# Expert gate of the MoE stage split between ScalarE and VectorE, with a half folded into w3 and a wait added before the pad scatter

A Trainium2 kernel in raw Bass, reviewed for correctness before it was run.

## The reference

~~~python
import numpy as np
import jax
import jax.numpy as jnp
def _softmax(x, axis=-1):
    return jax.nn.softmax(x, axis=axis)
def _gelu(x):
    return jax.nn.gelu(x, approximate=True)
def _silu(x):
    return jax.nn.silu(x)
def _sigmoid(x):
    return jax.nn.sigmoid(x)
def _layernorm(x, axis=-1, eps=1e-05):
    m = jnp.mean(x, axis=axis, keepdims=True)
    v = jnp.var(x, axis=axis, keepdims=True)
    return (x - m) / jnp.sqrt(v + eps)
def _scatter_add(tgt, idx, src, axis=0):
    return tgt.at[idx].add(src)
def _segment_sum(src, seg, n):
    return jax.ops.segment_sum(src, seg, n)
kernel_name = 'mk_adj_ffn_d1_adj_r2_904bc1'
def setup_inputs(seed: int=0):
    np.random.seed(seed)
    _w = jnp.asarray
    def _rec_inputs():
        import jax
        import jax.numpy as jnp
        _gk = jax.random.key(seed)
        x = -0.0002928 + 1 * jax.random.normal(jax.random.fold_in(_gk, 1), (128, 128, 128), jnp.float32)
        _a = jax.random.bernoulli(jax.random.fold_in(_gk, 2), 0.0625, (128, 128, 128))
        adj = _a
        return (x, adj)
    x, adj = _rec_inputs()
    def _L0_gnn_setup():
        import jax, jax.numpy as jnp
        import numpy as np
        B, L, CIN, COUT, HEADS = (8, 1024, 128, 128, 4)
        HD = COUT // HEADS
        NEG_SLOPE = 0.2
        key = jax.random.key(seed)
        k1, k2, k3, k4, k5 = jax.random.split(key, 5)
        x = jax.random.normal(k1, (B, L, CIN), dtype=jnp.float32)
        adj_mask = jax.random.randint(k2, (B, L, L), 0, 2) > 0
        W = jax.random.normal(k3, (COUT, CIN), dtype=jnp.float32) * (1.0 / np.sqrt(CIN))
        att_src = jax.random.normal(k4, (1, HEADS, 1, HD), dtype=jnp.float32) * 0.1
        att_dst = jax.random.normal(k5, (1, HEADS, 1, HD), dtype=jnp.float32) * 0.1
        return {'x': x, 'adj_mask': adj_mask, 'W': W, 'att_src': att_src, 'att_dst': att_dst}
    _L0_gnn_all = _L0_gnn_setup()
    _L0_gnn_in = {k: v for k, v in _L0_gnn_all.items() if k in ('W', 'att_src', 'att_dst')}
    del _L0_gnn_all
    def _L0_ffn_setup():
        import jax, jax.numpy as jnp
        import numpy as np
        B, T, C = (64, 192, 128)
        NH, NKV = (4, 2)
        HD = C // NH
        NREP = NH // NKV
        NE, TOPK = (8, 2)
        HID = int(8 / 3 * C)
        EPS_RMS = 1e-06
        def _rope_tables(t_len):
            inv_freq = 1.0 / 10000.0 ** (np.arange(0, HD, 2, dtype=np.float32) / HD)
            t = np.arange(t_len, dtype=np.float32)
            freqs = np.outer(t, inv_freq)
            emb = np.concatenate([freqs, freqs], axis=-1)
            return (jnp.asarray(np.cos(emb)), jnp.asarray(np.sin(emb)))
        def _rotate_half(x):
            h = x.shape[-1] // 2
            return jnp.concatenate([-x[..., h:], x[..., :h]], axis=-1)
        def _rmsnorm(v, w):
            return v * jax.lax.rsqrt(jnp.mean(v * v, axis=-1, keepdims=True) + EPS_RMS) * w
        key = jax.random.key(seed)
        ks = jax.random.split(key, 10)
        s = lambda k, shape: jax.random.normal(k, shape, jnp.float32) * 0.02
        return {'x': jax.random.normal(ks[0], (B, T, C), jnp.float32), 'ln1_w': jnp.ones((C,), jnp.float32), 'ln2_w': jnp.ones((C,), jnp.float32), 'wq': s(ks[1], (NH * HD, C)), 'wk': s(ks[2], (NKV * HD, C)), 'wv': s(ks[3], (NKV * HD, C)), 'wo': s(ks[4], (C, C)), 'router_w': s(ks[5], (NE, C)), 'w1': s(ks[6], (NE, HID, C)), 'w2': s(ks[7], (NE, C, HID)), 'w3': s(ks[8], (NE, HID, C))}
    _L0_ffn_all = _L0_ffn_setup()
    _L0_ffn_in = {k: v for k, v in _L0_ffn_all.items() if k in ('ln1_w', 'ln2_w', 'wq', 'wk', 'wv', 'wo', 'router_w', 'w1', 'w2', 'w3')}
    del _L0_ffn_all
    return {'x': x, 'adj': adj, 'L0_gnn_W': _L0_gnn_in['W'], 'L0_gnn_att_src': _L0_gnn_in['att_src'], 'L0_gnn_att_dst': _L0_gnn_in['att_dst'], 'L0_ffn_ln1_w': _L0_ffn_in['ln1_w'], 'L0_ffn_ln2_w': _L0_ffn_in['ln2_w'], 'L0_ffn_wq': _L0_ffn_in['wq'], 'L0_ffn_wk': _L0_ffn_in['wk'], 'L0_ffn_wv': _L0_ffn_in['wv'], 'L0_ffn_wo': _L0_ffn_in['wo'], 'L0_ffn_router_w': _L0_ffn_in['router_w'], 'L0_ffn_w1': _L0_ffn_in['w1'], 'L0_ffn_w2': _L0_ffn_in['w2'], 'L0_ffn_w3': _L0_ffn_in['w3']}
def reference(x, adj, L0_gnn_W, L0_gnn_att_src, L0_gnn_att_dst, L0_ffn_ln1_w, L0_ffn_ln2_w, L0_ffn_wq, L0_ffn_wk, L0_ffn_wv, L0_ffn_wo, L0_ffn_router_w, L0_ffn_w1, L0_ffn_w2, L0_ffn_w3):
    import jax
    import jax.numpy as jnp
    def _L0_gnn_ref(x, adj_mask, W, att_src, att_dst):
        import jax, jax.numpy as jnp
        import numpy as np
        B, L, CIN, COUT, HEADS = (8, 1024, 128, 128, 4)
        HD = COUT // HEADS
        NEG_SLOPE = 0.2
        Bb, Ll, _ = x.shape
        h = jnp.einsum('blc,oc->blo', x, W).reshape(Bb, Ll, HEADS, HD).transpose(0, 2, 1, 3)
        a_src = jnp.sum(h * att_src, axis=-1, keepdims=True)
        a_dst = jnp.sum(h * att_dst, axis=-1, keepdims=True)
        e = a_src + jnp.swapaxes(a_dst, 2, 3)
        e = jnp.where(e >= 0, e, NEG_SLOPE * e)
        fill = jnp.finfo(e.dtype).min
        e = jnp.where(adj_mask[:, None, :, :], e, fill)
        alpha = jax.nn.softmax(e, axis=-1)
        out = jnp.einsum('bhij,bhjd->bhid', alpha, h)
        return out.transpose(0, 2, 1, 3).reshape(Bb, Ll, COUT)
    def _L0_ffn_ref(x, ln1_w, ln2_w, wq, wk, wv, wo, router_w, w1, w2, w3):
        import jax, jax.numpy as jnp
        import numpy as np
        B, T, C = (64, 192, 128)
        NH, NKV = (4, 2)
        HD = C // NH
        NREP = NH // NKV
        NE, TOPK = (8, 2)
        HID = int(8 / 3 * C)
        EPS_RMS = 1e-06
        def _rope_tables(t_len):
            inv_freq = 1.0 / 10000.0 ** (np.arange(0, HD, 2, dtype=np.float32) / HD)
            t = np.arange(t_len, dtype=np.float32)
            freqs = np.outer(t, inv_freq)
            emb = np.concatenate([freqs, freqs], axis=-1)
            return (jnp.asarray(np.cos(emb)), jnp.asarray(np.sin(emb)))
        def _rotate_half(x):
            h = x.shape[-1] // 2
            return jnp.concatenate([-x[..., h:], x[..., :h]], axis=-1)
        def _rmsnorm(v, w):
            return v * jax.lax.rsqrt(jnp.mean(v * v, axis=-1, keepdims=True) + EPS_RMS) * w
        Bx, Tx, Cx = x.shape
        h = _rmsnorm(x, ln1_w)
        q = (h @ wq.T).reshape(Bx, Tx, NH, HD).transpose(0, 2, 1, 3)
        k = (h @ wk.T).reshape(Bx, Tx, NKV, HD).transpose(0, 2, 1, 3)
        v = (h @ wv.T).reshape(Bx, Tx, NKV, HD).transpose(0, 2, 1, 3)
        cos, sin = _rope_tables(Tx)
        cos, sin = (cos[None, None], sin[None, None])
        q = q * cos + _rotate_half(q) * sin
        k = k * cos + _rotate_half(k) * sin
        k = jnp.repeat(k, NREP, axis=1)
        v = jnp.repeat(v, NREP, axis=1)
        scores = jnp.einsum('bhtd,bhsd->bhts', q, k) / jnp.sqrt(jnp.float32(HD))
        causal = jnp.tril(jnp.ones((Tx, Tx), dtype=bool))
        scores = jnp.where(causal[None, None], scores, jnp.float32(-1e+30))
        att = jax.nn.softmax(scores, axis=-1)
        y = jnp.einsum('bhts,bhsd->bhtd', att, v).transpose(0, 2, 1, 3).reshape(Bx, Tx, Cx)
        x = x + y @ wo.T
        flat = _rmsnorm(x, ln2_w).reshape(-1, Cx)
        probs = jax.nn.softmax(flat @ router_w.T, axis=-1)
        tp, ti = jax.lax.top_k(probs, TOPK)
        tp = tp / (jnp.sum(tp, axis=-1, keepdims=True) + 1e-09)
        weights = jnp.sum(tp[..., None] * jax.nn.one_hot(ti, NE, dtype=flat.dtype), axis=1)
        out = jnp.zeros_like(flat)
        for e in range(NE):
            hh = jax.nn.silu(flat @ w1[e].T) * (flat @ w3[e].T)
            out = out + weights[:, e:e + 1] * (hh @ w2[e].T)
        return x + out.reshape(Bx, Tx, Cx)
    x = x + _L0_gnn_ref(_layernorm(x, axis=-1), adj, L0_gnn_W, L0_gnn_att_src, L0_gnn_att_dst)
    x = x + _L0_ffn_ref(_layernorm(x, axis=-1), L0_ffn_ln1_w, L0_ffn_ln2_w, L0_ffn_wq, L0_ffn_wk, L0_ffn_wv, L0_ffn_wo, L0_ffn_router_w, L0_ffn_w1, L0_ffn_w2, L0_ffn_w3)
    return x
_drawn_inputs = setup_inputs
def setup_inputs(seed=0):
    import zlib
    import numpy as np
    out = dict(_drawn_inputs(seed))
    spreads = {'L0_ffn_ln1_w': (1.0, 0.6), 'L0_ffn_ln2_w': (1.0, 0.6)}
    factors = {'L0_ffn_wq': 8.0,
     'L0_ffn_wk': 8.0,
     'L0_ffn_wv': 8.0,
     'L0_ffn_wo': 8.0,
     'L0_ffn_router_w': 8.0,
     'L0_ffn_w1': 8.0,
     'L0_ffn_w2': 8.0,
     'L0_ffn_w3': 8.0}
    for name, (base, spread) in spreads.items():
        noise = np.random.default_rng([zlib.crc32(name.encode()), seed]).standard_normal(out[name].shape)
        drawn = base * np.exp(spread * noise) if base else spread * noise
        out[name] = jnp.asarray(drawn.astype(out[name].dtype))
    for name, factor in factors.items():
        out[name] = (out[name] * factor).astype(out[name].dtype)
    return out
~~~

## The kernel before

This version passed the check below.

Parts that the change does not touch are left out, as marked.

~~~python
from contextlib import ExitStack
import numpy as np
import concourse.bass as bass
from concourse import mybir
from concourse.alu_op_type import AluOpType as ALU
F32 = mybir.dt.float32
BF16 = mybir.dt.bfloat16
U8 = mybir.dt.uint8
U32 = mybir.dt.uint32
I32 = mybir.dt.int32
ACT = mybir.ActivationFunctionType
AX = mybir.AxisListType
B, L, C = 128, 128, 128
NH, HD = 4, 32
NE, HID = 8, 341
GB = 4
NG = B // GB
GW, HW = HD + 2, HD + 1
SKEW = HD - 1
HC = [(0, 128), (128, 128), (256, HID - 256)]
ROW = C + 2
REGION = B + 1
NT = 2 * B + NE
TOK = B * L
BIG = float(2.0 ** 100)
RING = 8
NT16 = 16
NW = NT // RING
EPS_LN, EPS_RMS, EPS_TOP = 1e-5, 1e-6, 1e-9
ROUTE = 28
ORDER = """E.x.0 T.yT E.l.0 G.xn G.h A.hN E.u.0 G.p1.0 T.wo E.x.1 G.p1.1 A.q E.u.1 G.o1.0 A.k E.t.0 T.ms A.kr E.x.2 A.kk E.l.2 E.l.6 E.d.0 G.v1.0 E.u.2 E.l.1
E.t.1 A.v G.o1.1 T.f E.x.3 A.s2.0 T.lg E.u.3 E.d.1 A.o2.0 E.l.7 A.s2.1 G.v1.1 A.v2.0 E.x.4 E.t.2 G.p1.2 A.s2.2 E.d.2 T.rank E.u.4 A.o2.1 E.l.3 E.t.3
G.o1.2 T.sc G.p1.3 E.x.5 A.s2.3 E.d.3 G.v1.2 A.v2.1 T.tab E.t.4 E.u.5 G.o1.3 A.o2.2 E.d.4 E.x.6 G.v1.3 A.v2.2 E.t.5 N.nx E.u.6 E.d.5 E.x.7 A.o2.3 M.na
E.l.5 E.t.6 E.u.7 E.d.6 E.t.7 A.v2.3 E.d.7 E.l.4""".split()
def tables():
    inv = (1.0 / 10000.0 ** (np.arange(0, HD, 2, dtype=np.float32) / HD)).astype(np.float32)
    fr = np.outer(np.arange(L, dtype=np.float32), inv)
    emb = np.concatenate([fr, fr], -1)
    cos, sin = np.cos(emb).T.astype(np.float32), np.sin(emb).T.astype(np.float32)
    sin = np.concatenate([-sin[:HD // 2], sin[HD // 2:]])
    cos, sin = np.tile(cos, (NH, 1)), np.tile(sin, (NH, 1))
    scale = np.float32(1.0) / np.sqrt(np.float32(HD))
    rope = np.stack([cos * scale, sin * scale, cos, sin], 1).astype(np.float32)
    p = np.arange(128, dtype=np.float32)
    small = np.zeros((128, 3 * NE + 1 + 2 * GB), np.float32)
    small[:, 0:NE] = np.arange(NE)
    small[:, NE:2 * NE] = np.arange(NE) * REGION * L
    small[:, 2 * NE] = p
    first = np.arange(2)[:, None] * TOK + np.arange(GB)[None] * L
    small[:, 3 * NE + 1:] = p[:, None] + first.reshape(1, -1) - GB * L
    e = np.arange(NE, dtype=np.float32)
    queue = np.zeros((1, 9 + NE * NE + NT16 * NE), np.float32)
# ... lines 53 to 58 left out
def gnn_moe_block(nc, x, adj, W, WT, att_src, att_dst, ln1, ln2, wq, wqr, wk, wkr, wv, wo, router,
                  w1, w3, w2, rope_h, ident_h, causal_h, before_h, small_h, queue_h, out):
    ctx = ExitStack()
    with ctx:
        def sb(name, shape, dt=F32):
            return ctx.enter_context(nc.sbuf_tensor(name, shape, dt))
        def sem(name):
            return ctx.enter_context(nc.semaphore(name))
        def two(name, shape, dt=F32):
            return [sb(f"{name}{i}", shape, dt) for i in range(2)]
        def dram(name, shape):
            return nc.dram_tensor(name, shape, F32, kind="Internal").ap()
# ... lines 71 to 129 left out
        pos, mp = sb("pos", [L, GB, NE]), sb("mp", [L, 2, GB, NE])
        runc = two("runc", [128, NE])
        dcur = two("dcur", [L, 2 * GB])
        slotf = sb("slotf", [L, 2 * GB])
        slot = two("slot", [L, 2 * GB], I32)
        padx = sb("padx", [L, 2 * NE, ROW])
        padi = sb("padi", [128, NE], I32)
        cnti, fulli = sb("cnti", [1, NE], I32), sb("fulli", [1, NE], I32)
        taken = two("taken", [1, NE + 1])
        avail, cum, ends = sb("avail", [1, NE]), sb("cum", [1, NE]), sb("ends", [1, NE, NE])
        past, hop = sb("past", [1, NT16, NE]), sb("hop", [1, NT16, NE])
        jump, hops, quota = sb("jump", [1, NE]), sb("hops", [1, NT16]), sb("quota", [1, NE])
        exf = sb("exf", [1, NT16])
        exi, tri = two("exi", [1, RING], I32), two("tri", [1, RING], I32)
        exl, trl = sb("exl", [1, NT16], I32), sb("trl", [1, NT16], I32)
        xt = [sb(f"xt{i}", [128, ROW]) for i in range(RING)]
        ys = [sb(f"ys{i}", [128, C]) for i in range(RING)]
        xT, sg, hu, hsT = two("xT", [C, 128]), two("sg", [128, HID]), two("hu", [128, HID]), two("hsT", [128, 3, 128])
        c_in = [[x1[i], z[i], y[i]] for i in range(2)]
        c_s, c_o = [xs[0], xs[1]], [bs[0], bs[1]]
        bank = [ctx.enter_context(nc.psum_tensor(f"bank{i}", [128, 512], F32)) for i in range(8)]
        g0, g2, a0, a1, t2, m0, m1, m2 = bank
        gp = [g0, g2]
        x_p, h1_p, h3_p, hs_p, y_p = m0, m0, m1, m2, m2
        names = """ld_c ld_w prep0 prep prep_ps half_ ready wscale xl0 xl1 al0 al1
        mask st_g mv_g ve_g rstd xn xnT_ps xnT hp_ps hE P_ps t u m1 e1 pT1_ps pT1 pv1 ri1 og x1
        st_a mv_a va norm_a z hN hT_ps hT proj qa qb qT ka kb kk kd kp vE s_ps m2 e2
        pT2_ps pT2 pv2 ri2 y yT_ps yT wo_ps x2 sq ve_t r3 fx fx1 fT_ps fT lg_ps route e8 onehot
        rank_ps base bst0 bst1 sc0 sc1 padst padsc tabw table
        tab last xtr xT h1 h3 htr sg hu hsT yp ys
        ci0 ci1 csum cnt_ cout ost0 ost1 turn_dve turn_pool turn_pe turn_sp""".split()
        names += [f"{n}{r}" for n in ("xq", "zs") for r in range(RING)]
        TABLE = 14
        S = {n: sem("s_" + n) for n in names}
        block = ctx.enter_context(nc.Block())
        def heads(ps, at, n):
            a = ps[:, 0:1]
            return bass.AP(a.tensor, a.offset + at, [a.ap[0], [128 + SKEW, NH], [1, n]])
        def late(v, k):
            return not isinstance(v, int) or v >= k
        def phase1(eng, steps):
            def body(g, p, on):
                shifted = {"M": steps(g + 1, 1 - p), "B": steps(g - 1, 1 - p)}
                now = steps(g, p)
                for step in ORDER:
                    stage, name, *j = step.split(".")
                    parts = shifted.get(stage, now)
                    if {"M": "G", "B": "T"}.get(stage, stage) in on and name in parts:
# ... lines 178 to 197 left out
        NCONST = 17 + 2 * NH
# ... lines 199 to 206 left out
        def _(sp):
# ... lines 208 to 220 left out
            def steps(g, p):
                def nx():
                    n, q = g + 1, 1 - p
                    if late(n, 2):
# ... lines 225 to 228 left out
                    if isinstance(n, int) and n == 1:
                        sp.dma_start(w1_s[:], w1).then_inc(S["ld_w"], 16)
                        sp.dma_start(w3_s[:], w3).then_inc(S["ld_w"], 16)
                        for c, (o, m) in enumerate(HC):
                            sp.dma_start(w2_s[0:m, :, c, :], w2[:, o:o + m, :].rearrange("e p c -> p e c")).then_inc(S["ld_w"], 16)
# ... lines 234 to 241 left out
                def load_tile(r):
                    w = g - 4
                    if r == 0 and is_last(w):
# ... lines 245 to 247 left out
                        for q in range(2):
                            sp.wait_ge(S[f"sc{q}"], 8 * 16 * NG // 2)
                    elif r == 0:
                        sp.wait_ge(S["table"], w + 1)
                        sp.wait_ge(S[f"sc{p}"], 64 * (w - p) + 128)
                        sp.wait_ge(S[f"sc{1 - p}"], 64 * (w + p) + 128)
                    if r == 0:
                        sp.sem_inc(S["turn_sp"], 1)
# ... lines 256 to 260 left out
            phase1(sp, steps)
            sp.wait_ge(S["bst0"], 16 * (NG // 2))
            sp.wait_ge(S["bst1"], 16 * (NG // 2))
            for r in range(RING):
                sp.wait_ge(S[f"zs{r}"], 16 * NT // RING)
# ... lines 266 to 278 left out
        def _(pool):
# ... lines 280 to 291 left out
            def steps(g, p):
                a, t = g - 1, g - 2
                def nx():
                    n, q = g + 1, 1 - p
                    pool.wait_ge(S[f"al{q}"], (n - q) * 8 + 16)
                    if late(n, 1):
                        pool.wait_ge(S["P_ps"], 4 * n)
                    pool.sem_inc(S["turn_pool"], 1)
                    pool.tensor_scalar(mask[:], adj8[q][:], BIG, -BIG, ALU.mult, ALU.add).then_inc(S["mask"], 1)
                    if late(n, 1):
                        pool.wait_ge(S["xn"], 4 * n)
                    pool.wait_ge(S["ve_g"], n + 1)
                    pool.tensor_tensor(rstd[:], ve_g[:], half[:, 0, :], ALU.pow).then_inc(S["rstd"], 1)
                def na():
                    pool.wait_ge(S["va"], a + 1)
                    if late(a, 1):
                        pool.wait_ge(S["hN"], 4 * a)
                    pool.tensor_tensor(rr[:], va[:], half[:], ALU.pow).then_inc(S["norm_a"], 1)
                def ms_():
# ... lines 311 to 317 left out
                    pool.wait_ge(S["x2"], t + 1)
                    pool.tensor_tensor(bs[p][:], x1[p][:], x2[:], ALU.add).then_inc(S["base"], 1)
                def v1(j):
                    pool.wait_ge(S["og"], 4 * g + j + 1)
                    if j == 0 and late(g, 2):
                        pool.wait_ge(S["hN"], 4 * (g - 1))
                        pool.wait_ge(S["base"], g - 1)
                    pool.tensor_tensor(x1[p][:, j, :], xs[p][:, j, :], og[:, j, :], ALU.add).then_inc(S["x1"], 1)
                def sc():
                    pool.wait_ge(S["route"], ROUTE * t + ROUTE)
                    pool.wait_ge(S["fx1"], t + 1)
                    pool.sem_inc(S["turn_pool"], 1)
                    for k in range(2):
                        for j in range(GB):
                            i = k * GB + j
                            pool.indirect_dma_start(routed, bass.IndirectOffsetOnAxis(slot[p][:, i:i + 1], 0),
                                                    fx[k][p][:, j, :], None).then_inc(S[f"sc{p}"], 16)
                    if isinstance(t, int) and t == NG - 1:
                        pool.wait_ge(S["tab"], 1)
                        for e in range(NE):
                            pool.indirect_dma_start(routed, bass.IndirectOffsetOnAxis(padi[:, e:e + 1], 0),
                                                    padx[:, e, :], None).then_inc(S["padsc"], 16)
                def scatter(r):
                    pool.wait_ge(S["ys"], (g - 4) * RING + r + 1)
                    pool.sem_inc(S["turn_pool"], 1)
                    pool.indirect_dma_start(parts, bass.IndirectOffsetOnAxis(xt[r][:, C:C + 1].bitcast(I32), 0),
                                            ys[r][:], None).then_inc(S[f"zs{r}"], 16)
                return {"nx": nx, "na": na, "ms": ms_, "v1": v1, "sc": sc, "d": scatter}
            phase1(pool, steps)
        @block.scalar
        def _(act):
            def steps(g, p):
                a, t = g - 1, g - 2
                def yT_():
                    act.wait_ge(S["yT_ps"], t + 1)
                    if late(t, 1):
                        act.wait_ge(S["wo_ps"], t)
                    act.activation(yT[:].rearrange("c b l -> c (b l)"), t2[:], ACT.Copy).then_inc(S["yT"], 1)
                def xn_():
                    act.wait_ge(S["xnT_ps"], g + 1)
                    if late(g, 1):
                        act.wait_ge(S["P_ps"], 4 * g)
                    act.activation(xnT[:].rearrange("c b l -> c (b l)"), g2[:], ACT.Copy).then_inc(S["xnT"], 1)
                def hN_():
                    act.wait_ge(S["hT_ps"], a + 1)
                    if late(a, 1):
                        act.wait_ge(S["proj"], 5 * a)
                    act.activation(hT[:].rearrange("c b l -> c (b l)"), a1[:], ACT.Copy).then_inc(S["hT"], 1)
                def h():
                    act.wait_ge(S["hp_ps"], g + 1)
# ... lines 368 to 370 left out
                    for i in range(2):
                        act.activation(hE[:, 2 * i:2 * i + 2, 0:NH * GW].rearrange("p b (h w) -> p b h w", w=GW)[:, :, :, 0:HD + 1],
                                       gp[i][:, 0:2 * NH * (HD + 1)].rearrange("p (b h w) -> p b h w", b=2, h=NH),
                                       ACT.Copy).then_inc(S["hE"], 1)
                def v():
                    act.wait_ge(S["proj"], 5 * a + 5)
                    if late(a, 1):
                        act.wait_ge(S["pv2"], 4 * a)
                    act.activation(vE[:, :, 0:NH * HW].rearrange("p b (h w) -> p b h w", w=HW)[:, :, :, 0:HD],
                                   a0[:].rearrange("p (b h w) -> p b h w", b=GB, h=NH), ACT.Copy).then_inc(S["vE"], 1)
                def kk_():
                    act.wait_ge(S["kk"], a + 1)
                    if late(a, 1):
                        act.wait_ge(S["s_ps"], 4 * a)
                    for h in (2, 3):
                        o = slice(h * HD, (h + 1) * HD)
                        act.activation(kbd[o, :, h, :], kk[o, :, :], ACT.Copy).then_inc(S["kp"], 1)
                def wo_():
                    act.wait_ge(S["x2"], t + 1)
# ... lines 390 to 395 left out
                def f_():
                    act.wait_ge(S["fT_ps"], t + 1)
                    if late(t, 1):
                        act.wait_ge(S["lg_ps"], t)
                    act.activation(fT[:].rearrange("c b l -> c (b l)"), t2[:], ACT.Copy).then_inc(S["fT"], 1)
                    if late(t, 2):
                        act.wait_ge(S[f"sc{p}"], 64 * (t - p))
                    for j in range(GB):
                        last = act.activation(fx[1][p][:, j, 0:C], x2[:, j, :], ACT.Copy, scale=r3[:, j:j + 1])
# ... lines 405 to 418 left out
                        act.wait_ge(S["pT2_ps"], 4 * a + j - 1)
                    for h in range(NH):
                        last = act.activation(p2[j % 2][:, h, :], a0[:, h * L:(h + 1) * L], ACT.Exp, bias=nm2[:, j, h:h + 1])
                    last.then_inc(S["e2"], 1)
                def out1(j):
                    act.wait_ge(S["pT1_ps"], 4 * g + j + 1)
                    if late(g, 1) or j >= 2:
                        act.wait_ge(S["pv1"], 4 * g + j - 1)
                    act.activation(pT1[j % 2][:].rearrange("c b l -> c (b l)"), g2[:], ACT.Copy).then_inc(S["pT1"], 1)
                def out2(j):
                    act.wait_ge(S["pT2_ps"], 4 * a + j + 1)
                    if late(a, 1) or j >= 2:
                        act.wait_ge(S["pv2"], 4 * a + j - 1)
                    act.activation(pT2[j % 2][:].rearrange("c b l -> c (b l)"), a1[:], ACT.Copy).then_inc(S["pT2"], 1)
                def rank():
                    if isinstance(g, int) and g == 2:
                        act.wait_ge(S["ld_w"], 16 * 5)
                        act.activation(w1_s[:], w1_s[:], ACT.Copy, scale=ln2c[:]).then_inc(S["wscale"], 1)
                        act.activation(w3_s[:], w3_s[:], ACT.Copy, scale=ln2c[:]).then_inc(S["wscale"], 1)
                k8 = (g - 4) * RING
                def gate(r):
                    act.wait_ge(S["h1"], k8 + r + 1)
                    if late(k8, 1) or r >= 2:
                        act.wait_ge(S["hu"], k8 + r - 1)
                    act.activation(sg[r % 2][:], h1_p[:, 0:HID], ACT.Silu).then_inc(S["sg"], 1)
                def out_h(r):
                    act.wait_ge(S["htr"], k8 + r + 1)
                    if late(k8, 1) or r >= 2:
                        act.wait_ge(S["yp"], k8 + r - 1)
                    act.activation(hsT[r % 2][:, 0:2, :].rearrange("p a b -> p (a b)"), hs_p[:, 0:256], ACT.Copy)
                    act.activation(hsT[r % 2][0:HC[2][1], 2, :], hs_p[0:HC[2][1], 256:384], ACT.Copy).then_inc(S["hsT"], 1)
                return {"yT": yT_, "xn": xn_, "hN": hN_, "h": h, "v": v, "kk": kk_, "wo": wo_, "f": f_, "lg": lg_, "rank": rank,
                        "p1": exp1, "s2": exp2, "o1": out1, "o2": out2, "u": gate, "t": out_h}
            act.wait_ge(S["ready"], 4)
            act.wait_ge(S["prep"], 1)
            phase1(act, steps)
            with act.Fori(0, NG // 2) as i:
                g = i * 2
                for p in range(2):
                    act.wait_ge(S["cout"], g + p + 1)
                    act.dma_start(out[bass.ds((g + p) * GB, GB)].rearrange("b l c -> l b c"), c_o[p][:]).then_inc(S[f"ost{p}"], 16)
            act.wait_ge(S["ost0"], 16 * (NG // 2))
            act.wait_ge(S["ost1"], 16 * (NG // 2))
        @block.vector
        def _(dve):
            dve.wait_ge(S["ld_c"], 16 * NCONST)
            dve.wait_ge(S["prep0"], 2)
            dve.memset(onesb[:], 1.0)
            dve.tensor_copy(identb[:], ident[:])
            dve.tensor_copy(causal[:], tmp_f[:, 0, :])
            dve.tensor_copy(before[:], tmp_f[:, 1, :])
            dve.tensor_copy(runc[1][:], region0)
            dve.tensor_copy(dcur[1][:], small[:, 3 * NE + 1:])
            dve.tensor_copy(taken[0][:], queue[:, 0:NE + 1])
            dve.tensor_copy(taken[1][:], queue[:, 0:NE + 1])
            dve.tensor_scalar(projw[:], projw[:], ln1c[:], None, ALU.mult)
            dve.tensor_scalar(wv_s[:], wv_s[:], ln1c[:], None, ALU.mult)
            dve.tensor_scalar(rout[:], rout[:], ln2c[:], None, ALU.mult)
            dve.wait_ge(S["prep_ps"], 1)
            dve.tensor_copy(wh[:, :, HD], a0[:, 0:NH])
            dve.tensor_copy(wd[:], a0[:, NH:2 * NH].unsqueeze(2).broadcast_to([C, NH, L])).then_inc(S["prep"], 1)
            dve.wait_ge(S["prep"], 1)
            dve.wait_ge(S["ready"], 4)
            def steps(g, p):
                a, t, pa = g - 1, g - 2, 1 - p
                n_route = [0]
                def link(ins, last=True):
                    n_route[0] += 1
                    ins.then_inc(S["route"], 1)
                    if last:
                        dve.wait_ge(S["route"], ROUTE * t + n_route[0])
                def nx():
                    n, q = g + 1, 1 - p
                    dve.wait_ge(S[f"xl{q}"], (n - q) * 8 + 16)
                    if late(n, 1):
                        dve.wait_ge(S["rstd"], n)
                        dve.wait_ge(S["xn"], 4 * n)
                    for j in range(GB):
                        dve.bn_stats(st_g[:, j, :], xs[q][:, j, :]).then_inc(S["st_g"], 1)
# ... lines 498 to 501 left out
                    dve.wait_ge(S["mv_g"], 4 * n + 4)
                    dve.tensor_scalar(ve_g[:], mv_g[:, :, 1], EPS_LN, None, ALU.add).then_inc(S["ve_g"], 1)
                def na():
                    dve.wait_ge(S["x1"], 4 * a + 4)
                    if late(a, 1):
                        dve.wait_ge(S["norm_a"], a)
                        dve.wait_ge(S["hN"], 4 * a)
                    for j in range(GB):
                        dve.bn_stats(st_a[:, j, :], x1[pa][:, j, :]).then_inc(S["st_a"], 1)
# ... lines 511 to 516 left out
                    dve.tensor_scalar(va[:, 0, :], v, EPS_LN, None, ALU.add)
                    dve.tensor_scalar(va[:, 1, :], v, 1.0 + EPS_RMS, EPS_RMS * EPS_LN, ALU.mult, ALU.add).then_inc(S["va"], 1)
                def xn_():
                    dve.wait_ge(S["rstd"], g + 1)
                    if late(g, 1):
                        dve.wait_ge(S["xnT_ps"], g)
                    for j in range(GB):
                        dve.tensor_scalar(xn[:, j, :], xs[p][:, j, :], mv_g[:, j, 0:1], rstd[:, j:j + 1],
                                          ALU.subtract, ALU.mult).then_inc(S["xn"], 1)
                def hN_():
                    dve.wait_ge(S["norm_a"], a + 1)
# ... lines 528 to 531 left out
                    for j in range(GB):
                        dve.tensor_scalar(hN[:, j, :], x1[pa][:, j, :], mv_a[:, j, 0:1], rr[:, 1, j:j + 1],
                                          ALU.subtract, ALU.mult)
                        dve.tensor_scalar(z[pa][:, j, :], x1[pa][:, j, :], mv_a[:, j, 0:1], rr[:, 0, j:j + 1],
                                          ALU.subtract, ALU.mult).then_inc(S["hN"], 1)
                def wo_():
                    dve.wait_ge(S["wo_ps"], t + 1)
# ... lines 539 to 541 left out
                    dve.tensor_tensor(x2[:].rearrange("p b c -> p (b c)"), t2[:],
                                      z[p][:].rearrange("p b c -> p (b c)"), ALU.add).then_inc(S["x2"], 1)
                def ms_():
                    dve.wait_ge(S["sq"], t + 1)
                    if late(t, 1):
                        dve.wait_ge(S["r3"], t)
                    dve.tensor_scalar(ve_t[:], ms[:], 1.0 / C, EPS_RMS, ALU.mult, ALU.add).then_inc(S["ve_t"], 1)
                def f_():
                    dve.wait_ge(S["r3"], t + 1)
                    if late(t, 2):
                        dve.wait_ge(S[f"sc{p}"], 64 * (t - p))
                    for j in range(GB):
                        dve.tensor_scalar(fx[0][p][:, j, 0:C], x2[:, j, :], r3[:, j:j + 1], None,
                                          ALU.mult).then_inc(S["fx"], 1)
                def turn(dst, src, i, n):
                    dve.wait_ge(S["proj"], 5 * a + n)
                    return dve.tensor_tensor(dst[:], src[:].rearrange("c (b l) -> c b l", b=GB),
                                             rope[:, i, :].unsqueeze(1).broadcast_to([C, GB, L]), ALU.mult)
                def q_():
# ... lines 561 to 567 left out
                    dve.wait_ge(S["qb"], a + 1)
                    dve.tensor_tensor(qT[:], qa[:], qb[:], ALU.add).then_inc(S["qT"], 1)
                def k_():
                    turn(ka, a0, 2, 3).then_inc(S["ka"], 1)
                def kr_():
                    turn(kb, a1, 3, 4).then_inc(S["kb"], 1)
                def kk_():
                    dve.wait_ge(S["ka"], a + 1)
                    dve.wait_ge(S["kb"], a + 1)
                    dve.tensor_tensor(kk[:], ka[:], kb[:], ALU.add).then_inc(S["kk"], 1)
                    dve.wait_ge(S["kk"], a + 1)
                    for h in (0, 1):
                        o = slice(h * HD, (h + 1) * HD)
                        dve.tensor_copy(kbd[o, :, h, :], kk[o, :, :]).then_inc(S["kd"], 1)
                def scores1(j):
                    dve.wait_ge(S["P_ps"], 4 * g + j + 1)
                    dve.wait_ge(S["hE"], 2 * g + 2)
                    if late(g, 1) or j:
                        dve.wait_ge(S["u"], 4 * g + j)
                    dve.tensor_tensor(tb[:], g0[:].rearrange("p (h l) -> p h l", h=NH),
                                      hE[:, j, 0:NH * GW].rearrange("p (h w) -> p h w", w=GW)[:, :, HD:HD + 1].broadcast_to([L, NH, L]),
                                      ALU.add).then_inc(S["t"], 1)
                    dve.wait_ge(S["t"], 4 * g + j + 1)
                    if late(g, 1) or j >= 2:
                        dve.wait_ge(S["e1"], 4 * g + j - 1)
                    u = ub[j % 2]
                    dve.scalar_tensor_tensor(out=u[:].rearrange("p h l -> p (h l)"), in0=tb[:].rearrange("p h l -> p (h l)"), scalar=0.2,
                                             in1=tb[:].rearrange("p h l -> p (h l)"), op0=ALU.mult, op1=ALU.max).then_inc(S["u"], 1)
                    dve.wait_ge(S["u"], 4 * g + j + 1)
                    if late(g, 1) and j == 0:
                        dve.wait_ge(S["e1"], 4 * g)
                    dve.tensor_reduce(nm1[:, j, :], u[:], AX.X, ALU.max, negate=True).then_inc(S["m1"], 1)
                def max2(j):
                    dve.wait_ge(S["s_ps"], 4 * a + j + 1)
                    if late(a, 1) and j == 0:
# ... lines 603 to 605 left out
                def mix(j, ps, pv, ri, s_ri, dst, s_dst, one, n):
# ... lines 607 to 609 left out
                    dve.tensor_tensor(dst[:, j, :].rearrange("p (h d) -> p h d", h=NH), heads(ps, 0, HD),
                                      ri[:, j, :].unsqueeze(2).broadcast_to([L, NH, HD]), ALU.mult).then_inc(S[s_dst], 1)
                def mix1(j):
                    if late(g, 1) and j == 0:
                        dve.wait_ge(S["x1"], 4 * g)
                    mix(j, g2, "pv1", ri1, "ri1", og, "og", GW - 1, g)
                def mix2(j):
                    if late(a, 2) and j == 0:
                        dve.wait_ge(S["yT_ps"], a - 1)
                    mix(j, a1, "pv2", ri2, "ri2", y[pa], "y", HD, a)
                def route1():
# ... lines 621 to 646 left out
                    for k in range(2):
                        link(dve.tensor_copy(fx[k][p][:, :, C].bitcast(I32), dcur[p][:, k * GB:(k + 1) * GB]), k == 1)
                def route2():
                    dve.wait_ge(S["rank_ps"], t + 1)
                    link(dve.tensor_tensor(pos[:], t2[:, 0:GB * NE].rearrange("p (b e) -> p b e", e=NE),
# ... lines 652 to 657 left out
                def pick(w, n, full, old, experts, tiles):
# ... lines 659 to 679 left out
                    return link
                def tab():
                    w = t - 1
                    if isinstance(w, int) and w < 0:
                        return
                    if late(w, 2):
                        dve.wait_ge(S["yp"], RING * (w - 1))
                    old, new = taken[p], taken[1 - p]
                    link = pick(w, RING, 0, old, exi[1 - p][:], tri[1 - p][:])
                    link(dve.scalar_tensor_tensor(out=quota[:], in0=quota[:], scalar=float(RING), in1=avail[:],
                                                  op0=ALU.add, op1=ALU.min))
                    dve.scalar_tensor_tensor(out=new[:, 0:NE], in0=quota[:], scalar=0.0, in1=old[:, 0:NE],
                                             op0=ALU.max, op1=ALU.add).then_inc(S["table"], 1)
                    if isinstance(t, int) and t == NG - 1:
                        dve.tensor_scalar(padi[:], runc[p][:], partno, None, ALU.add).then_inc(S["tab"], 1)
                        dve.wait_ge(S["table"], NG - 1)
                        pick(w + 1, NT16, L - 1, new, exl[:], trl[:])
                        dve.nop().then_inc(S["last"], 1)
                k8 = (g - 4) * RING
                def out_x(r):
                    dve.wait_ge(S["xtr"], k8 + r + 1)
                    if late(k8, 1) or r >= 2:
                        dve.wait_ge(S["h3"], k8 + r - 1)
                    dve.tensor_copy(xT[r % 2][:], x_p[:, 0:128]).then_inc(S["xT"], 1)
                def gated(r):
                    dve.wait_ge(S["h3"], k8 + r + 1)
                    dve.wait_ge(S["sg"], k8 + r + 1)
                    if late(k8, 1) or r >= 2:
                        dve.wait_ge(S["htr"], k8 + r - 1)
                    dve.tensor_tensor(hu[r % 2][:], h3_p[:, 0:HID], sg[r % 2][:], ALU.mult).then_inc(S["hu"], 1)
                def weigh(r):
                    dve.wait_ge(S["yp"], k8 + r + 1)
                    if late(k8, 1):
                        dve.wait_ge(S[f"zs{r}"], 2 * k8)
                    dve.tensor_scalar(ys[r][:], y_p[:, 0:C], xt[r][:, C + 1:C + 2], None, ALU.mult).then_inc(S["ys"], 1)
                return {"nx": nx, "na": na, "xn": xn_, "hN": hN_, "wo": wo_, "ms": ms_, "f": f_, "q": q_, "k": k_, "kr": kr_, "kk": kk_, "lg": route1,
                        "rank": route2, "tab": tab, "p1": scores1, "s2": max2, "v1": mix1, "v2": mix2, "x": out_x, "u": gated, "d": weigh}
            phase1(dve, steps)
            def total(g, p):
                dve.wait_ge(S[f"ci{p}"], 24 * (g - p) + 48)
                b_, y0, y1 = c_in[p]
                if late(g, 2):
                    dve.wait_ge(S[f"ost{p}"], 8 * (g - p))
                dve.tensor_tensor(c_s[p][:], y0[:], y1[:], ALU.add).then_inc(S["cnt_"], 1)
                dve.wait_ge(S["cnt_"], g + 1)
                dve.tensor_tensor(c_o[p][:], c_s[p][:], b_[:], ALU.add).then_inc(S["cout"], 1)
            total(0, 0)
            total(1, 1)
            with dve.Fori(1, NG // 2) as i:
                for p in range(2):
                    total(i * 2 + p, p)
        @block.tensor
        def _(pe):
            pe.wait_ge(S["ld_c"], 16 * NCONST)
            pe.matmul(a0[:, 0:2 * NH], w_oc[:], att[:], start=True, stop=True).then_inc(S["prep_ps"], 1)
# ... lines 735 to 740 left out
            def steps(g, p):
# ... lines 742 to 747 left out
                def xn_():
                    pe.wait_ge(S["xn"], 4 * g + 4)
                    if late(g, 1):
                        pe.wait_ge(S["og"], 4 * g)
                    flip(g2, xn).then_inc(S["xnT_ps"], 1)
                def hN_():
                    pe.wait_ge(S["hN"], 4 * a + 4)
                    if late(a, 1):
                        pe.wait_ge(S["y"], 4 * a)
                    flip(a1, hN).then_inc(S["hT_ps"], 1)
                def wo_():
                    pe.wait_ge(S["yT"], t + 1)
                    for j in range(GB):
                        last = pe.matmul(t2[:, j * C:(j + 1) * C], yT[:, j, :], wo_s[:], start=True, stop=True)
# ... lines 762 to 812 left out
                def probs1(j):
# ... lines 814 to 816 left out
                    else:
                        pe.wait_ge(S["hE"], 2 * g + 2)
                    flip(g2, p1[j % 2]).then_inc(S["pT1_ps"], 1)
                def probs2(j):
                    pe.wait_ge(S["e2"], 4 * a + j + 1)
# ... lines 822 to 841 left out
                def lg_():
# ... lines 843 to 845 left out
                    last.then_inc(S["lg_ps"], 1)
                def rank():
                    pe.wait_ge(S["route"], ROUTE * t + 13)
                    for j in range(GB + 1):
                        o = t2[:, j * NE:(j + 1) * NE]
                        if j < GB:
                            last = pe.matmul(o, before[:], ohb[:, j, :], start=True, stop=j == 0)
                        for i in range(j):
                            last = pe.matmul(o, onesb[:], ohb[:, i, :], start=j == GB and i == 0, stop=i == j - 1)
                    last.then_inc(S["rank_ps"], 1)
                k8 = (g - 4) * RING
                def expert(r):
                    return pe.value_load(expert_at(g - 4, p, r), min_val=0, max_val=NE - 1)
                def turn_x(r):
                    if isinstance(g, int) and g == 4 and r == 0:
                        pe.wait_ge(S["wscale"], 2)
                    pe.wait_ge(S[f"xq{r}"], 2 * k8 + 16)
                    if late(k8, 1) or r:
                        pe.wait_ge(S["sg"], k8 + r)
                    pe.transpose(x_p[:, 0:128], xt[r][:, 0:C], ident[:]).then_inc(S["xtr"], 1)
                def up(r):
                    q = r % 2
                    if r == 0:
                        if is_last(g - 4):
                            pe.wait_ge(S["last"], 1)
                        else:
                            pe.wait_ge(S["table"], g - 3)
                        pe.sem_inc(S["turn_pe"], 1)
                    e = expert(r)
                    pe.wait_ge(S["xT"], k8 + r + 1)
                    pe.matmul(h1_p[:, 0:HID], xT[q][:], w1_s[:, bass.ds(e, 1), :].rearrange("c a n -> c (a n)"),
                              start=True, stop=True).then_inc(S["h1"], 1)
                    if late(k8, 1) or r:
                        pe.wait_ge(S["hu"], k8 + r)
                    pe.matmul(h3_p[:, 0:HID], xT[q][:], w3_s[:, bass.ds(e, 1), :].rearrange("c a n -> c (a n)"),
                              start=True, stop=True).then_inc(S["h3"], 1)
                def turn_h(r):
                    pe.wait_ge(S["hu"], k8 + r + 1)
                    if late(k8, 1) or r:
                        pe.wait_ge(S["ys"], k8 + r)
                    for c, (o, n) in enumerate(HC):
                        last = pe.transpose(hs_p[0:n, c * 128:(c + 1) * 128], hu[r % 2][:, o:o + n], ident[:])
                    last.then_inc(S["htr"], 1)
                def down(r):
                    e = expert(r)
                    pe.wait_ge(S["hsT"], k8 + r + 1)
                    for c, (o, n) in enumerate(HC):
                        last = pe.matmul(y_p[:, 0:C], hsT[r % 2][0:n, c, :], w2_s[0:n, bass.ds(e, 1), c, :].rearrange("p a c -> p (a c)"),
                                         start=c == 0, stop=c == 2)
                    last.then_inc(S["yp"], 1)
                return {"yT": yT_, "xn": xn_, "hN": hN_, "wo": wo_, "h": h_, "t": turn_h, "q": q_, "k": k_, "kr": kr_, "v": v_, "f": f_, "lg": lg_,
                        "rank": rank, "p1": term1, "s2": score2, "o1": probs1, "o2": probs2, "v1": values1, "v2": values2,
                        "x": turn_x, "u": up, "d": down}
            phase1(pe, steps)
def kernel(**inputs):
# ... lines 901 to 922 left out
    args = [nc.dram_tensor(k, v.shape, mybir.dt.from_np(v.dtype), kind="ExternalInput").ap() for k, v in arrays.items()]
    out = nc.dram_tensor("out_0", (B, L, C), F32, kind="ExternalOutput").ap()
# ... lines 925 to 928 left out
~~~

## The change

The change evaluates the experts' silu gate through the half-argument identity silu(h) = h·(1 + tanh(h/2))/2. ScalarE applies its function to h1 at scale 0.5, a new VectorE step forms (sg + 1)·h1 in `hg`, and the existing product with h3 follows as its own step `E.g`. The factor one half is folded into the resident w3 through `ln2h`. In the last group, Pool also waits for all row scatters before it writes the pad rows.

~~~diff
--- before.py
+++ after.py
@@ -27,12 +27,12 @@
 NT16 = 16
 NW = NT // RING
 EPS_LN, EPS_RMS, EPS_TOP = 1e-5, 1e-6, 1e-9
 ROUTE = 28
-ORDER = """E.x.0 T.yT E.l.0 G.xn G.h A.hN E.u.0 G.p1.0 T.wo E.x.1 G.p1.1 A.q E.u.1 G.o1.0 A.k E.t.0 T.ms A.kr E.x.2 A.kk E.l.2 E.l.6 E.d.0 G.v1.0 E.u.2 E.l.1
-E.t.1 A.v G.o1.1 T.f E.x.3 A.s2.0 T.lg E.u.3 E.d.1 A.o2.0 E.l.7 A.s2.1 G.v1.1 A.v2.0 E.x.4 E.t.2 G.p1.2 A.s2.2 E.d.2 T.rank E.u.4 A.o2.1 E.l.3 E.t.3
-G.o1.2 T.sc G.p1.3 E.x.5 A.s2.3 E.d.3 G.v1.2 A.v2.1 T.tab E.t.4 E.u.5 G.o1.3 A.o2.2 E.d.4 E.x.6 G.v1.3 A.v2.2 E.t.5 N.nx E.u.6 E.d.5 E.x.7 A.o2.3 M.na
-E.l.5 E.t.6 E.u.7 E.d.6 E.t.7 A.v2.3 E.d.7 E.l.4""".split()
+ORDER = """E.x.0 T.yT E.l.0 G.xn G.h A.hN E.u.0 E.g.0 G.p1.0 T.wo E.x.1 G.p1.1 A.q E.u.1 E.g.1 G.o1.0 A.k E.t.0 T.ms A.kr E.x.2 A.kk E.l.2 E.l.6 E.d.0 G.v1.0 E.u.2 E.g.2 E.l.1
+E.t.1 A.v G.o1.1 T.f E.x.3 A.s2.0 T.lg E.u.3 E.g.3 E.d.1 A.o2.0 E.l.7 A.s2.1 G.v1.1 A.v2.0 E.x.4 E.t.2 G.p1.2 A.s2.2 E.d.2 T.rank E.u.4 E.g.4 A.o2.1 E.l.3 E.t.3
+G.o1.2 T.sc G.p1.3 E.x.5 A.s2.3 E.d.3 G.v1.2 A.v2.1 T.tab E.t.4 E.u.5 E.g.5 G.o1.3 A.o2.2 E.d.4 E.x.6 G.v1.3 A.v2.2 E.t.5 N.nx E.u.6 E.g.6 E.d.5 E.x.7 A.o2.3 M.na
+E.l.5 E.t.6 E.u.7 E.g.7 E.d.6 E.t.7 A.v2.3 E.d.7 E.l.4""".split()
 def tables():
     inv = (1.0 / 10000.0 ** (np.arange(0, HD, 2, dtype=np.float32) / HD)).astype(np.float32)
     fr = np.outer(np.arange(L, dtype=np.float32), inv)
     emb = np.concatenate([fr, fr], -1)
@@ -144,8 +144,9 @@
         exl, trl = sb("exl", [1, NT16], I32), sb("trl", [1, NT16], I32)
         xt = [sb(f"xt{i}", [128, ROW]) for i in range(RING)]
         ys = [sb(f"ys{i}", [128, C]) for i in range(RING)]
         xT, sg, hu, hsT = two("xT", [C, 128]), two("sg", [128, HID]), two("hu", [128, HID]), two("hsT", [128, 3, 128])
+        hg, ln2h = two("hg", [128, HID]), sb("ln2h", [C, 1])
         c_in = [[x1[i], z[i], y[i]] for i in range(2)]
         c_s, c_o = [xs[0], xs[1]], [bs[0], bs[1]]
         bank = [ctx.enter_context(nc.psum_tensor(f"bank{i}", [128, 512], F32)) for i in range(8)]
         g0, g2, a0, a1, t2, m0, m1, m2 = bank
@@ -155,9 +156,9 @@
         mask st_g mv_g ve_g rstd xn xnT_ps xnT hp_ps hE P_ps t u m1 e1 pT1_ps pT1 pv1 ri1 og x1
         st_a mv_a va norm_a z hN hT_ps hT proj qa qb qT ka kb kk kd kp vE s_ps m2 e2
         pT2_ps pT2 pv2 ri2 y yT_ps yT wo_ps x2 sq ve_t r3 fx fx1 fT_ps fT lg_ps route e8 onehot
         rank_ps base bst0 bst1 sc0 sc1 padst padsc tabw table
-        tab last xtr xT h1 h3 htr sg hu hsT yp ys
+        tab last xtr xT h1 h3 htr sg hg hu hsT yp ys
         ci0 ci1 csum cnt_ cout ost0 ost1 turn_dve turn_pool turn_pe turn_sp""".split()
         names += [f"{n}{r}" for n in ("xq", "zs") for r in range(RING)]
         TABLE = 14
         S = {n: sem("s_" + n) for n in names}
@@ -333,8 +334,10 @@
                             pool.indirect_dma_start(routed, bass.IndirectOffsetOnAxis(slot[p][:, i:i + 1], 0),
                                                     fx[k][p][:, j, :], None).then_inc(S[f"sc{p}"], 16)
                     if isinstance(t, int) and t == NG - 1:
                         pool.wait_ge(S["tab"], 1)
+                        for q in range(2):
+                            pool.wait_ge(S[f"sc{q}"], 8 * 16 * NG // 2)
                         for e in range(NE):
                             pool.indirect_dma_start(routed, bass.IndirectOffsetOnAxis(padi[:, e:e + 1], 0),
                                                     padx[:, e, :], None).then_inc(S["padsc"], 16)
                 def scatter(r):
@@ -433,15 +436,15 @@
                 def rank():
                     if isinstance(g, int) and g == 2:
                         act.wait_ge(S["ld_w"], 16 * 5)
                         act.activation(w1_s[:], w1_s[:], ACT.Copy, scale=ln2c[:]).then_inc(S["wscale"], 1)
-                        act.activation(w3_s[:], w3_s[:], ACT.Copy, scale=ln2c[:]).then_inc(S["wscale"], 1)
+                        act.activation(w3_s[:], w3_s[:], ACT.Copy, scale=ln2h[:]).then_inc(S["wscale"], 1)
                 k8 = (g - 4) * RING
                 def gate(r):
                     act.wait_ge(S["h1"], k8 + r + 1)
                     if late(k8, 1) or r >= 2:
-                        act.wait_ge(S["hu"], k8 + r - 1)
-                    act.activation(sg[r % 2][:], h1_p[:, 0:HID], ACT.Silu).then_inc(S["sg"], 1)
+                        act.wait_ge(S["hg"], k8 + r - 1)
+                    act.activation(sg[r % 2][:], h1_p[:, 0:HID], ACT.Silu, scale=0.5).then_inc(S["sg"], 1)
                 def out_h(r):
                     act.wait_ge(S["htr"], k8 + r + 1)
                     if late(k8, 1) or r >= 2:
                         act.wait_ge(S["yp"], k8 + r - 1)
@@ -468,8 +471,9 @@
             dve.tensor_copy(causal[:], tmp_f[:, 0, :])
             dve.tensor_copy(before[:], tmp_f[:, 1, :])
             dve.tensor_copy(runc[1][:], region0)
             dve.tensor_copy(dcur[1][:], small[:, 3 * NE + 1:])
+            dve.tensor_scalar(ln2h[:], ln2c[:], 0.5, None, ALU.mult)
             dve.tensor_copy(taken[0][:], queue[:, 0:NE + 1])
             dve.tensor_copy(taken[1][:], queue[:, 0:NE + 1])
             dve.tensor_scalar(projw[:], projw[:], ln1c[:], None, ALU.mult)
             dve.tensor_scalar(wv_s[:], wv_s[:], ln1c[:], None, ALU.mult)
@@ -700,21 +704,27 @@
                     dve.wait_ge(S["xtr"], k8 + r + 1)
                     if late(k8, 1) or r >= 2:
                         dve.wait_ge(S["h3"], k8 + r - 1)
                     dve.tensor_copy(xT[r % 2][:], x_p[:, 0:128]).then_inc(S["xT"], 1)
+                def gate(r):
+                    dve.wait_ge(S["sg"], k8 + r + 1)
+                    if late(k8, 1) or r >= 2:
+                        dve.wait_ge(S["hu"], k8 + r - 1)
+                    dve.scalar_tensor_tensor(out=hg[r % 2][:], in0=sg[r % 2][:], scalar=1.0, in1=h1_p[:, 0:HID],
+                                             op0=ALU.add, op1=ALU.mult).then_inc(S["hg"], 1)
                 def gated(r):
                     dve.wait_ge(S["h3"], k8 + r + 1)
-                    dve.wait_ge(S["sg"], k8 + r + 1)
+                    dve.wait_ge(S["hg"], k8 + r + 1)
                     if late(k8, 1) or r >= 2:
                         dve.wait_ge(S["htr"], k8 + r - 1)
-                    dve.tensor_tensor(hu[r % 2][:], h3_p[:, 0:HID], sg[r % 2][:], ALU.mult).then_inc(S["hu"], 1)
+                    dve.tensor_tensor(hu[r % 2][:], h3_p[:, 0:HID], hg[r % 2][:], ALU.mult).then_inc(S["hu"], 1)
                 def weigh(r):
                     dve.wait_ge(S["yp"], k8 + r + 1)
                     if late(k8, 1):
                         dve.wait_ge(S[f"zs{r}"], 2 * k8)
                     dve.tensor_scalar(ys[r][:], y_p[:, 0:C], xt[r][:, C + 1:C + 2], None, ALU.mult).then_inc(S["ys"], 1)
                 return {"nx": nx, "na": na, "xn": xn_, "hN": hN_, "wo": wo_, "ms": ms_, "f": f_, "q": q_, "k": k_, "kr": kr_, "kk": kk_, "lg": route1,
-                        "rank": route2, "tab": tab, "p1": scores1, "s2": max2, "v1": mix1, "v2": mix2, "x": out_x, "u": gated, "d": weigh}
+                        "rank": route2, "tab": tab, "p1": scores1, "s2": max2, "v1": mix1, "v2": mix2, "x": out_x, "u": gate, "g": gated, "d": weigh}
             phase1(dve, steps)
             def total(g, p):
                 dve.wait_ge(S[f"ci{p}"], 24 * (g - p) + 48)
                 b_, y0, y1 = c_in[p]
@@ -860,9 +870,9 @@
                     if isinstance(g, int) and g == 4 and r == 0:
                         pe.wait_ge(S["wscale"], 2)
                     pe.wait_ge(S[f"xq{r}"], 2 * k8 + 16)
                     if late(k8, 1) or r:
-                        pe.wait_ge(S["sg"], k8 + r)
+                        pe.wait_ge(S["hg"], k8 + r)
                     pe.transpose(x_p[:, 0:128], xt[r][:, 0:C], ident[:]).then_inc(S["xtr"], 1)
                 def up(r):
                     q = r % 2
                     if r == 0:
~~~

## The check

The check is the build for the chip, then a run in the instruction-level simulator with its race detector on. The run must end, and the outputs must be finite and agree with the reference within bounds. The ways it can end:

A. it passes
B. a data race: two accesses to the same memory (SBUF, PSUM or DRAM) that nothing orders, a PSUM bank conflict among them
C. a semaphore race: a wait that different increments can meet, or an increment or clear that is not ordered with a wait and can change what the wait sees
D. deadlock or hang: instructions wait on each other for ever, whether the build finds the cycle, the simulator stops, or the run times out
E. NaN or inf turns up in an output or on the way
F. wrong values: finite, but they differ from the reference by more than the check allows
G. a read of memory that was never written or still holds another tile's data, or an access out of bounds
H. the build refuses the kernel: no space, an operand or instruction that the hardware rules do not allow, or a check of the builder such as low-precision accumulation
I. the chip stops the program with an error

## The review, before the run

**Numerics of the gate (least trusted).** The new chain has three parts:
- ScalarE: `act.activation(sg[r % 2][:], h1_p[:, 0:HID], ACT.Silu, scale=0.5)`.
- VectorE: `hg = (sg + 1.0) * h1_p`.
- VectorE: `hu = h3_p * hg`, where w3 was scaled by `ln2h` = 0.5·ln2.

"ScalarE: Activation LUTs" in the Trainium skill gives the instruction as func(scale·in + bias), so `sg` = silu(h/2). The product is therefore h·(1 + silu(h/2))/2 · h3.

The identity that fits the +1, the half scale and the halved w3 is silu(h) = h·(1 + tanh(h/2))/2. It needs Tanh, and the line still says `ACT.Silu`. The earlier version passed with `ACT.Silu` as the whole gate, so the enum does mean silu.

| h | code | reference |
|---|---|---|
| 1 | 0.656 | 0.731 |
| 2 | 1.731 | 1.762 |
| 4 | 5.52 | 3.93 |
| -2 | -0.731 | -0.238 |
| -4 | -1.52 | -0.072 |

The inputs reach these values. w1 has a spread of 0.16, and the normalised row times ln2 has an rms near 1.4, so h1 has a spread of about 0.16·√128·1.4 ≈ 2.6. w2 (0.16) over 341 hidden units brings an expert's output to order 10, which dominates the residual. The error is a large fraction of the output, far beyond rounding. Nothing later corrects it.

**Bank m0 (`x_p` and `h1_p`).** PE writes h1; ScalarE reads it after `h1`; VectorE reads it after `sg`, so the two readers are in sequence. The next transpose into the bank now waits `S["hg"], k8 + r`, the later reader. `up(r)` follows `turn_x(r)` on PE for every r. Safe.

**sg.** ScalarE rewrites `sg[r % 2]` after `hg >= k8 + r - 1`, when the VectorE gate of tile r-2 has finished. Safe.

**hg.** VectorE's `gated` waits `hg >= k8 + r + 1` for its own read after write. `gate(r)` waits `hu >= k8 + r - 1` before reuse. Safe.

**m1 and hu.** `up` waits `hu >= k8 + r` before h3 overwrites the bank. `gated` waits `htr >= k8 + r - 1` before it rewrites `hu`. Safe.

**Order and deadlock.** Each `E.g.r` directly follows `E.u.r`. The `htr` it needs comes from `E.t.(r-2)`, which stands earlier for r = 2 to 7; r = 0 and 1 use the previous trip's t.6 and t.7. `E.x.(r+1)` comes after `E.u.r`, so PE's wait on `hg` is met by an earlier step. "g" is a key only in VectorE's dictionary among those shown.

**Counts.** `hg` rises once per tile, eight per trip, matching k8 = (g-4)·8. It has a single incrementer.

**Pool wait.** `8 * 16 * NG // 2` = 2048. Each parity gets 16 groups × 8 scatters × 16 = 2048, all issued before the wait, so it is reached.

**ln2h.** It is written after `ld_c` and before the VectorE instruction that increments `prep`. ScalarE waits `prep >= 1` before phase 1. This is the idiom that the other prepared constants rely on.

**Build rules.** The new `scalar_tensor_tensor` has one SBUF and one PSUM input, and so does `gated`; this meets the limit of one PSUM tensor input in "PSUM — Partial Sum Buffer" of the Trainium skill. The extra SBUF is 2·341·4 + 4 bytes, about 2.7 KiB per partition. The visible tensors suggest about 170 KiB in use. The semaphore list reaches 124, below the 256 on the core, of which some are reserved.

**NaN and unwritten reads.** `hg` is fully written over 341 columns before it is read, and the values stay finite.

Chances: A 3%, B 2%, C 1%, D 1%, E 1%, F 90%, G 1%, H 1%, I 0%.
Forecast: F

## The result

The version gave wrong values.

~~~text
output 0 (128, 128, 128): relative error 8.491e-01 (under 2e-2 is asked for); farthest at (60, 105, 82): 331.6037902832031 for 113.6387710571289
~~~

## The repair

A later version passed the same check. Against the failing version:

~~~diff
--- before.py
+++ after.py
@@ -22,22 +22,22 @@
 REGION = B + 1
 NT = 2 * B + NE
 TOK = B * L
 BIG = float(2.0 ** 100)
 RING = 8
 NT16 = 16
 NW = NT // RING
 EPS_LN, EPS_RMS, EPS_TOP = 1e-5, 1e-6, 1e-9
 ROUTE = 28
-ORDER = """E.x.0 T.yT E.l.0 G.xn G.h A.hN E.u.0 E.g.0 G.p1.0 T.wo E.x.1 G.p1.1 A.q E.u.1 E.g.1 G.o1.0 A.k E.t.0 T.ms A.kr E.x.2 A.kk E.l.2 E.l.6 E.d.0 G.v1.0 E.u.2 E.g.2 E.l.1
-E.t.1 A.v G.o1.1 T.f E.x.3 A.s2.0 T.lg E.u.3 E.g.3 E.d.1 A.o2.0 E.l.7 A.s2.1 G.v1.1 A.v2.0 E.x.4 E.t.2 G.p1.2 A.s2.2 E.d.2 T.rank E.u.4 E.g.4 A.o2.1 E.l.3 E.t.3
-G.o1.2 T.sc G.p1.3 E.x.5 A.s2.3 E.d.3 G.v1.2 A.v2.1 T.tab E.t.4 E.u.5 E.g.5 G.o1.3 A.o2.2 E.d.4 E.x.6 G.v1.3 A.v2.2 E.t.5 N.nx E.u.6 E.g.6 E.d.5 E.x.7 A.o2.3 M.na
-E.l.5 E.t.6 E.u.7 E.g.7 E.d.6 E.t.7 A.v2.3 E.d.7 E.l.4""".split()
+ORDER = """E.x.0 E.l.0 T.yT G.xn E.l.1 G.h A.hN E.l.2 E.u.0 E.g.0 T.wo E.x.1 G.p1.0 A.q E.u.1 E.t.0 T.ms G.p1.1 E.x.2 E.g.1 A.k E.d.0 A.kr E.u.2 E.t.1 E.l.3
+G.o1.0 A.v T.f A.kk T.sc E.l.4 G.v1.0 E.g.2 E.x.3 G.p1.2 E.d.1 A.s2.0 T.lg E.t.2 E.u.3 A.o2.0 A.s2.1 G.o1.1 A.v2.0 E.x.4 E.g.3 E.d.2 T.rank N.nx E.u.4
+A.o2.1 E.t.3 G.p1.3 G.v1.1 E.x.5 A.s2.2 E.g.4 E.d.3 A.v2.1 E.u.5 E.t.4 E.g.5 A.s2.3 E.d.4 E.x.6 A.o2.2 G.o1.2 T.tab E.l.5 E.u.6 E.t.5 A.v2.2 G.v1.2
+E.g.6 E.d.5 A.o2.3 E.x.7 E.l.6 G.o1.3 E.t.6 E.u.7 E.g.7 G.v1.3 E.d.6 M.na E.t.7 A.v2.3 E.d.7 E.l.7""".split()
 def tables():
     inv = (1.0 / 10000.0 ** (np.arange(0, HD, 2, dtype=np.float32) / HD)).astype(np.float32)
     fr = np.outer(np.arange(L, dtype=np.float32), inv)
     emb = np.concatenate([fr, fr], -1)
     cos, sin = np.cos(emb).T.astype(np.float32), np.sin(emb).T.astype(np.float32)
     sin = np.concatenate([-sin[:HD // 2], sin[HD // 2:]])
     cos, sin = np.tile(cos, (NH, 1)), np.tile(sin, (NH, 1))
     scale = np.float32(1.0) / np.sqrt(np.float32(HD))
     rope = np.stack([cos * scale, sin * scale, cos, sin], 1).astype(np.float32)
@@ -437,19 +437,19 @@
                     if isinstance(g, int) and g == 2:
                         act.wait_ge(S["ld_w"], 16 * 5)
                         act.activation(w1_s[:], w1_s[:], ACT.Copy, scale=ln2c[:]).then_inc(S["wscale"], 1)
                         act.activation(w3_s[:], w3_s[:], ACT.Copy, scale=ln2h[:]).then_inc(S["wscale"], 1)
                 k8 = (g - 4) * RING
                 def gate(r):
                     act.wait_ge(S["h1"], k8 + r + 1)
                     if late(k8, 1) or r >= 2:
                         act.wait_ge(S["hg"], k8 + r - 1)
-                    act.activation(sg[r % 2][:], h1_p[:, 0:HID], ACT.Silu, scale=0.5).then_inc(S["sg"], 1)
+                    act.activation(sg[r % 2][:], h1_p[:, 0:HID], ACT.Tanh, scale=0.5).then_inc(S["sg"], 1)
                 def out_h(r):
                     act.wait_ge(S["htr"], k8 + r + 1)
                     if late(k8, 1) or r >= 2:
                         act.wait_ge(S["yp"], k8 + r - 1)
                     act.activation(hsT[r % 2][:, 0:2, :].rearrange("p a b -> p (a b)"), hs_p[:, 0:256], ACT.Copy)
                     act.activation(hsT[r % 2][0:HC[2][1], 2, :], hs_p[0:HC[2][1], 256:384], ACT.Copy).then_inc(S["hsT"], 1)
                 return {"yT": yT_, "xn": xn_, "hN": hN_, "h": h, "v": v, "kk": kk_, "wo": wo_, "f": f_, "lg": lg_, "rank": rank,
                         "p1": exp1, "s2": exp2, "o1": out1, "o2": out2, "u": gate, "t": out_h}
             act.wait_ge(S["ready"], 4)
~~~

## Which parts matter

Each of these was run through the same check:

- only the part of the repair at lines 31 to 34 (from `ORDER = """E.x.0 T.yT E.l.0 G.xn G.h A.hN E.u.0 E.g.0 G.p1.0 T.wo E.x.`) of the failing version: gave wrong values, as before
- only the part of the repair at lines 446 to 446 (from `act.activation(sg[r % 2][:], h1_p[:, 0:HID], ACT.Silu, scale=0.5).then`) of the failing version: passed the check

## Why

The fault is one function name. ScalarE evaluates `act.activation(sg[r % 2][:], h1_p[:, 0:HID], ACT.Silu, scale=0.5)`. An activation computes func(scale·in + bias), so with h = h1 this stores `sg` = silu(h/2).

The rest of the new chain is built for a different function:

- VectorE forms `hg` = (sg + 1)·h, with `scalar=1.0`, `op0=ALU.add, op1=ALU.mult`.
- It then multiplies by h3, which carries a factor 0.5 because w3 was scaled by `ln2h`.

The result is h·(1 + sg)/2 times the full h3. This equals silu(h)·h3 exactly when (1 + sg)/2 is the sigmoid of h, that is, when sg = tanh(h/2). With silu(h/2) in that place the gate is g(h) = h·(1 + silu(h/2))/2.

The two gates agree only near h = 0 and at a crossing near h = 2. Away from there they differ in kind:

- For large positive h the code grows like h/2 + h²/4, where silu grows like h. At h = 8 it gives 19.7 for 8.0.
- For large negative h the code tends to h/2, where silu tends to 0. At h = -8 it gives -3.71 for about -0.003.

With the drawn weights h1 has a spread of about 2.6, so many hidden units lie outside the narrow range of agreement. The wrong gate passes through w2 into every routed row. Router, attention and tables are computed without `sg`, so the choice of experts is not touched.

All values stay finite, which fits a report of wrong values with relative error 8.491e-01. The worst element, 331.6 for 113.6, is too large in the direction that the quadratic growth predicts. The exact figures were not derived.

In the repair, line 446 replaces `ACT.Silu` by `ACT.Tanh` and keeps `scale=0.5`. Run alone, this change passed. It is a cure and does not merely quiet the check: the identity silu(h) = h·(1 + tanh(h/2))/2 then holds up to rounding, and the +1, the half scale and `ln2h` all fit.

The new `ORDER` has nothing to do with the fault. Run alone it gave wrong values as before. The failing version's own `ORDER` passed once `Tanh` stood in the line.

That same run covers the rest of the change for this check: the `hg` semaphore, the moved wait before the transpose, the `E.g` steps and the added Pool wait before the pad scatter. It does not show whether the Pool wait was needed, since the version before passed without it. Going back to a full silu, with the half scale, the +1, the product with h1 in `hg` and `ln2h` removed, would restore the gate arithmetic of the version before, which passed; inside this version it was not run.

## On a chip

Yes: nothing about ordering or memory is involved, and an engine that computes func(scale·in + bias), as the Trainium skill's "ScalarE: Activation LUTs" states, would evaluate silu(h/2) and give the same wrong gate without any error. This rests on that page and the code; no run on a chip is shown.

## The review in hindsight

The review was right, in letter and in cause. The deciding step was to write out the whole chain as one formula, `ACT.Silu` with `scale=0.5`, then the add of 1, then the halved w3, and to set it beside the identity that needs tanh. The table of values at h = 1, 2, 4, -2 and -4, with the estimate that h1 spreads to about 2.6, turned a mismatch of names into a failure far above the bound. The table also kept the near match at h = 2 (1.731 for 1.762) from misleading.

The checks of banks and semaphores that it called safe are borne out by the run in which only line 446 was changed.

One statement rests on too little: "The visible tensors suggest about 170 KiB in use". Many of the allocations stand in lines that are left out, so no such total can be counted from the code shown. The extra 2.7 KiB is right, and the build did accept the kernel.

## What to carry to other kernels

When a change rewrites a function through an identity, its parts (the function name, the input scale, the added constant, a factor folded into a weight) stand in different places and on different engines. Multiply them out into one formula and compare it with the reference at several arguments of both signs, over the range that the inputs reach. A near match at one point proves little: here the two gates almost agree at h = 2 and are far apart at h = -4. Semaphores and buffers can all pass the check, as they did here, while the arithmetic is wrong.
